# A change to a kernel

A Trainium2 kernel in raw Bass. Each change is traced through the code before it is run; then its result is given, and at the end why.

## The inputs

The reference program's inputs, by name, type and shape:

~~~text
x: float32 [16, 128, 256]
ctx_1024: float32 [16, 128, 256]
L0_xattn_w_q: float32 [256, 256]
L0_xattn_w_kv: float32 [256, 32]
L0_xattn_w_concat: float32 [256, 256]
L0_ffn_attn_nw: float32 [256]
L0_ffn_attn_nb: float32 [256]
L0_ffn_wg: float32 [256, 8]
L0_ffn_inter_w: float32 [8, 256, 1024]
L0_ffn_inter_b: float32 [8, 1024]
L0_ffn_output_w: float32 [8, 1024, 256]
L0_ffn_output_b: float32 [8, 256]
L0_ffn_res_inter_w: float32 [256, 1024]
L0_ffn_res_inter_b: float32 [1024]
L0_ffn_res_output_w: float32 [1024, 256]
L0_ffn_res_output_b: float32 [256]
L0_ffn_res_coef: float32 [256, 2]
~~~

## The kernel

This version passes the check below. Parts that the changes do not touch are left out, as marked.

~~~python
import concourse.bass as bass
from concourse import mybir
from contextlib import ExitStack
def xattn_moe_ffn_kernel(nc, x, ctx, w_q, w_kv, w_c, nw, nb, wg, inter_w, inter_b, output_w, output_b,
                         res_inter_w, res_inter_b, res_output_w, res_output_b, res_coef, out):
    f32 = mybir.dt.float32
    f32r = mybir.dt.float32r
    bf16 = mybir.dt.bfloat16
    f16 = mybir.dt.float16
    u32 = mybir.dt.uint32
    ALU = mybir.AluOpType
    ACT = mybir.ActivationFunctionType
    AX = mybir.AxisListType.X
    P = 128
    NBATCH, L, D = x.shape
    S = NBATCH * L
    DH = w_kv.shape[1] // 2
    NH = D // DH
    E, _, F = inter_w.shape
    KC = D // P
    FC = F // P
    T = 2
    UT = T * P
    U = S // UT
    CAP = -(-S // E)
    assert CAP == UT and L == P and KC == 2
    N = U + E
    REP = 6
    KS = REP * DH
    NG = E + 2
# ... lines 31 to 37 stand in the diff
    Q = 2
    SCALE = float(DH) ** -0.5
    ROW = D + 2
    R_RES, R_NW, R_NB = E * FC, E * FC + FC, E * FC + FC + KC
    NVEC = R_NB + KC
# ... lines 43 to 45 left out
    dram_q = nc.dram_tensor("dram_q", [2, REP, P, KC * UT], bf16).ap()
    dram_k = nc.dram_tensor("dram_k", [2, REP, DH, UT], bf16).ap()
    disp = nc.dram_tensor("dispatched", [E * CAP + S, ROW], f32).ap()
    PERIOD = 31.98
    OWN = [0.0, 13.94, 43.2, 72.27]
    while len(OWN) < U + 3:
        OWN.append(OWN[-1] + PERIOD)
    AT0 = {
        "load": [-119.91], "ln1": [-73.69], "xn": [-66.92], "ctxT": [-61.87], "xT": [-40.76], "kv": [-37.78],
# ... lines 55 to 61 stand in the diff
    }
    AT1 = {
        "load": [-99.9], "ln1": [-77.08], "xn": [-50.43], "ctxT": [-48.78], "xT": [-41.65], "kv": [-46.17],
# ... lines 65 to 71 stand in the diff
    }
    AT = {
        "load": [-98.82], "ln1": [-69.02], "xn": [-48.54], "ctxT": [-48.69], "xT": [-41.01], "kv": [-46.16],
# ... lines 75 to 81 stand in the diff
    }
    EARLY = 0.01
    LAG_PE = {
        "core": [0.73], "gate": [0.42], "loc": [-0.73], "A": [-0.31], "B": [0.15], "PV": [-2.25], "part": [-0.7],
        "up": [-0.84], "down": [0.35], "oT": [1.52], "proj": [-0.17], "M": [-0.55], "q": [1.44], "kv": [0.6],
        "vt": [0.11], "xT": [-2.08], "ctxT": [1.42], "ein": [-2.8], "vec": [0.06],
    }
    LAG_ACT = {
        "core": [-0.0], "gw": [-2.2], "B": [0.0], "PV": [-2.27], "up": [0.13], "oT": [0.4], "M": [-1.84],
        "q": [0.97], "kv": [-0.05], "xT": [-2.06], "ctxT": [-0.92], "qmid": [-1.83], "ein": [-0.62],
        "ws1": [-1.12], "small": [3.84], "ws2": [-0.1],
    }
    LAG_DVE = {
        "core": [-0.6], "gate": [0.07], "loc": [0.0], "A": [0.0], "gw": [-2.85], "o": [-0.98], "proj": [-0.12],
        "M": [0.24], "vt": [0.0], "ln1": [0.85], "ln2": [0.1], "down": [-0.19], "ein": [0.11], "qrest": [-4.34],
        "small": [0.0], "vec": [0.0], "up": [1.48], "ws2": [-0.56], "xn": [-1.24], "qlast": [0.27], "ws1": [1.13],
    }
    LAG_POOL = {
        "core": [4.74], "gw": [-6.04], "kv": [-5.51], "ln1": [-3.91], "ln2": [-11.39], "xn": [-12.06],
        "bias": [-5.5], "down": [0.38], "qlast": [-0.2], "end": [-0.84], "small": [-0.06], "ws1": [1.57],
    }
    LAG_SP = {
        "load": [-4.81], "kspill": [-5.64], "qspill": [-0.35], "gather": [13.54], "M": [3.71], "wload": [0.2],
        "ein": [1.22], "down": [7.99], "zero": [3.09], "late": [0.29], "w1load": [-0.02], "end": [-0.43],
        "small": [0.55], "w2load": [0.66],
# ... lines 107 to 113 stand in the diff
        "period": 15.24, "up": [-3.77, -0.32, 1.13, 3.86],
        "down": [5.66, 9.32, 11.73, 12.18, 16.23, 16.4, 19.42, 19.48], "ein": [12.14], "first": [-2.36],
        "ws1": [-23.93, -23.41], "ws2": [-2.27, -1.67], "w1load": [31.31], "w2load": [47.77],
    }
    steps = []
    def add(time, *step):
        steps.append((time, len(steps), step))
    add(-200, "small")
    add(LOADS["late"][0], "late")
    add(LOADS["vec"][0], "vec")
# ... lines 124 to 130 stand in the diff
        add(max(OWN[u] + at["kspill"][0], free), "kspill", u)
        for i, phase in enumerate(at["qspill"]):
            add(max(OWN[u] + phase, free + 0.1 * (i + 1)), "qspill", u, i)
        for i in range(T):
            add(max(OWN[u] + at["gather"][i], free + 0.5 + 0.1 * i), "gather", u, i)
        for i in range(T - HALVES[u], T):
            add(OWN[u] + at["M"][i], "M", u, i + HALVES[u] - T)
        for kind in ("A", "B", "PV", "part", "o"):
            for i, phase in enumerate(at[kind]):
                add(OWN[u] + phase, kind, u, i)
        weighed = max(OWN[u + 1] + at["gw"][0] if u + 1 < U else 0, OWN[u] + at["loc"][0] + 0.1)
        add(weighed, "gw", u)
        add(max(OWN[u + 1] + at["bias"][0], weighed + 0.1), "bias", u)
        for c, phase in enumerate(at["up"]):
            add(OWN[u + 1] + phase, "up", u, c)
        for i, phase in enumerate(at["down"]):
            t, q = divmod(i, 4)
# ... lines 148 to 157 stand in the diff
        for i, phase in enumerate(EXPERT["down"]):
            add(own + phase, "down", U + e, i // 4, i % 4)
# ... lines 160 to 168 stand in the diff
    with ExitStack() as ex:
        def sb(name, shape, dt, stack=ex):
            return stack.enter_context(nc.sbuf_tensor(name, shape, dt))
        ident = sb("ident", [P, P], f32)
# ... lines 173 to 176 left out
        desc = sb("desc", [P, T, E], f32)
# ... lines 178 to 181 left out
        resb = sb("resb", [P, D], f32)
        rbias = sb("rbias", [P, D], f32)
        xs = sb("xs", [P, NBATCH, D], f32)
# ... lines 185 to 189 left out
        va2 = sb("va2", [P, NBATCH, 2], f32)
        yy = sb("yy", [P, NBATCH, 2], f32)
        oneplus = sb("oneplus", [P, NBATCH], f32)
        mrs = sb("mrs", [P, NBATCH], f32)
# ... lines 194 to 213 stand in the diff
        ge = sb("ge", [P, T, NG], f32)
        gkey = sb("gkey", [P, T, E], f32)
        gkm = sb("gkm", [P, T], f32)
        onehot = sb("onehot", [P, T, E], bf16)
        running = sb("running", [P, NBATCH + 1, E], bf16)
# ... lines 219 to 221 left out
        gloc = sb("gloc", [P, T, E], f32)
# ... lines 223 to 228 left out
        att = ex.enter_context(ExitStack())
        ctxs = sb("ctxs", [P, 2, T, D], f32, att)
        xn = sb("xn", [P, T, D], f32, att)
        ctxT = sb("ctxT", [P, KC, UT], f32, att)
        xT = sb("xT", [P, KC, UT], f32, att)
# ... lines 234 to 245 stand in the diff
        smax = sb("smax", [P, T, NH], f32, att)
        nmax = sb("nmax", [T * NH, 2, 2, P], bf16, att)
        p32 = sb("p32", [P, 2, HB, HB, P], f32, att)
        o_raw = sb("o_raw", [P, 2, HB, P], f32, att)
        o_rec = sb("o_rec", [P, 2, HB, HB], f32, att)
# ... lines 251 to 276 stand in the diff
            return i if u == 0 else HALVES[0] + u - 1
        def two(a):
            return a[:, :].rearrange("p (k t) -> p k t", k=KC)
        mbank = [ex.enter_context(nc.psum_tensor(f"mbank{i}", [P, 512], f32)) for i in range(2)]
        sbank = [ex.enter_context(nc.psum_tensor(f"sbank{i}", [P, 512], f32)) for i in range(2)]
        ubank = [ex.enter_context(nc.psum_tensor(f"ubank{i}", [P, 2, UT], f32)) for i in range(2)]
        pbank = [ex.enter_context(nc.psum_tensor(f"pbank{i}", [P, HB, P], f32)) for i in range(2)]
        sems = {}
        def sem(name):
            if name not in sems:
                sems[name] = ex.enter_context(nc.semaphore(name))
            return sems[name]
        RING = {"m": mbank, "s": sbank, "u": ubank, "p": pbank}
        FREED = {
# ... lines 291 to 294 left out
            "oT": ("oT_copied", lambda u: u + 1), "proj": ("x1_ready", lambda u: u + 1),
            "cT": ("ao_ready", lambda n: n + 1), "lg": ("gate_read", lambda u: u + 1),
            "loc": ("loc_read", lambda u: u + 1), "down": ("down_read", lambda n, t: T * n + t + 1),
            "A": ("a_read", lambda u, g: G * u + g + 1), "B": ("b_exp", lambda u, g: G * u + g + 1),
            "up": ("gelu_done", lambda n, c: 2 * (C2 * n + c + 1)),
            "PV": ("o_copied", lambda u, t: T * u + t + 1), "part": ("o_ready", lambda u, t: T * u + t + 1),
        }
        def uses(kind, *k):
            if kind == "vec":
                return [("m", "vec")]
            if kind in ("ctxT", "xT", "q", "kv", "vt", "M", "oT", "proj", "loc"):
                return [("m", kind) + k]
            if kind == "core":
                return [("m", "cT") + k]
            if kind == "ein":
                return [("m", "cT", U + k[0])]
            if kind == "gate":
# ... lines 312 to 323 left out
        place, before_it, held = {}, {}, {ring: [] for ring in RING}
# ... lines 325 to 334 left out
        def _(sp):
            def small():
# ... lines 337 to 346 left out
            def late():
# ... lines 348 to 352 left out
                sp.dma_start(wc[:, :, :], w_c.rearrange("(k p) n -> p k n", p=P)).then_inc(sem("wc_in"), 16)
                sp.dma_start(wg_raw[:, :, 0:E], wg.rearrange("(k p) n -> p k n", p=P)).then_inc(sem("wg_in"), 16)
                sp.dma_start(wg_raw[:, :, E:NG], res_coef.rearrange("(k p) n -> p k n", p=P))\
                  .then_inc(sem("wg_in"), 16)
                sp.dma_start(resb[:, :], res_output_b.partition_broadcast(P)).then_inc(sem("resb_in"), 16)
            def zero(b):
# ... lines 359 to 362 left out
                if b + 1 == E // 2:
                    sp.dma_start(out[S:S + 2 * CAP, :].rearrange("(t p) d -> p t d", p=P), zrow[:, :, 0:D])\
                      .then_inc(sem("acc_out"), 16)
            def load(u):
                sp.wait_ge(sem("ln1_var"), u - 1)
                sp.dma_start(xs[:, T * u:T * u + T, :], x_v[u]).then_inc(sem(f"x_in{u % 2}"), 16)
# ... lines 369 to 387 stand in the diff
            def k_spill(u):
                r = u % 2
                sp.wait_ge(sem("k_parts"), u + 1)
                if u >= 2:
                    sp.wait_ge(sem(f"stack_in{r}"), 16 * (u // 2))
                row = 0
                for parts in (3, 2, 1):
                    sp.dma_start(dram_k[r, row:row + parts].rearrange("a d t -> d a t"), kpart[:, r, 0:parts, :])\
                      .then_inc(sem(f"k_spill{r}"), 16)
                    row += parts
            def q_spill(u, i):
# ... lines 399 to 403 left out
                sp.dma_start(dram_q[r, row:row + times].rearrange("a p c -> p a c"),
                             qpart[:, r, i, :, :, :].rearrange("p t m x -> p (t m x)").unsqueeze(1)
                             .broadcast_to([P, times, T * KC * P])).then_inc(sem(f"q_spill{r}"), 16)
            def gather(u, i):
                r = u % 2
                if i == 0:
                    if u >= 2:
                        sp.wait_ge(sem("b_done"), G * (u - 1))
                    sp.wait_ge(sem(f"k_spill{r}"), 3 * 16 * (u // 2 + 1))
                    sp.dma_start(kstack[0:KS, r, :], dram_k[r].rearrange("a d t -> (a d) t")).then_inc(sem(f"stack_in{r}"), 16)
                    sp.wait_ge(sem(f"q_spill{r}"), 3 * 16 * (u // 2 + 1))
                sp.dma_start(qstack[0:KS, r, i, :, :].rearrange("r (h m) x -> r h (m x)", m=KC),
# ... lines 416 to 436 left out
            def down(n, t, q):
# ... lines 438 to 448 left out
        def _(pool):
            done = [0]
            def own(ins):
                done[0] += 1
                ins.then_inc(sem("pool_step"), 1)
                pool.wait_ge(sem("pool_step"), done[0])
            def small():
# ... lines 456 to 470 left out
                pool.memset(zrow[:, :, 0:D], 0.0).then_inc(sem("zrow_ready"), 1)
                pool.iota(zrow[:, :, D], [[P, 2 * T]], base=S, channel_multiplier=1,
                          allow_small_or_imprecise_dtypes=True).then_inc(sem("zrow_ready"), 1)
                pool.memset(zrow[:, :, D + 1], 0.0).then_inc(sem("zrow_ready"), 1)
# ... lines 475 to 479 left out
            def norm_x(u):
# ... lines 481 to 483 left out
                for t in range(T):
                    i = T * u + t
                    ins = pool.tensor_scalar(xn[:, t, :], xs[:, i, :], mv1[:, i, 0:1], rs1[:, i:i + 1],
                                             ALU.subtract, ALU.mult)
                ins.then_inc(sem("xn_ready"), 1)
            def k_parts(u):
                pool.wait_ge(sem("kv_copied"), u + 1)
                if u >= 2:
                    pool.wait_ge(sem(f"k_spill{u % 2}"), 3 * 16 * (u // 2))
# ... lines 493 to 496 left out
                pool.tensor_tensor(k[:, 2, :], kres[:, :], k[:, 1, :], ALU.subtract).then_inc(sem("k_parts"), 1)
# ... lines 498 to 503 left out
            def ln2(u):
# ... lines 505 to 516 left out
            def scatter(u):
# ... lines 518 to 522 left out
                pool.tensor_tensor(coef0[:, i:i + T], ge[:, :, E], grec[:, :, 1], ALU.mult).then_inc(sem("coef_ready"), 1)
# ... lines 524 to 526 left out
                pool.tensor_copy(core[:, u % 2, :, D], tokid[:, i:i + T]).then_inc(sem("slot_ready"), 1)
                pool.wait_ge(sem("slot_ready"), u + 1)
                if u == 0:
                    pool.wait_ge(sem("disp_zero"), 16 * (E // 2))
# ... lines 531 to 535 left out
            def bias(u):
# ... lines 537 to 539 left out
                for i in range(T * u, T * u + T):
                    own(pool.tensor_scalar(rbias[:, :], resb[:, :], coef0[:, i:i + 1], None, ALU.mult))
                    pool.tensor_tensor(xs[:, i, :], xs[:, i, :], rbias[:, :], ALU.add).then_inc(sem("xs_ready"), 1)
                    pool.wait_ge(sem("xs_ready"), i + 1)
            def down(n, t, q):
# ... lines 545 to 556 left out
            def end():
                for t in range(T):
                    pool.wait_ge(sem(f"y_out{t}"), 16 * E)
# ... lines 560 to 565 left out
        def _(pe):
            def claim(*key):
                earlier = before_it[key]
                if earlier is not None:
                    name, count = FREED[earlier[0]]
                    pe.wait_ge(sem(name), count(*earlier[1:]))
                return place[key]
            def transposes(dst, src, done):
                for kc in range(KC):
                    for t in range(T):
                        o = kc * UT + t * P
                        last = nc.tensor.transpose(dst[:, o:o + P], src[:, t, kc * P:(kc + 1) * P], ident[:, :])
                last.then_inc(sem(done), 1)
            def product(dst, w, v):
                for kc in range(len(w)):
                    last = nc.tensor.matmul(dst, w[kc], v[kc], start=(kc == 0), stop=(kc == len(w) - 1))
                return last
            def chunks(a, cols=slice(None)):
                return [a[:, kc, cols] for kc in range(KC)]
# ... lines 585 to 596 left out
            def kv(u):
# ... lines 598 to 601 left out
                product(b[0:64, 0:UT], chunks(wkv), chunks(ctxT)).then_inc(sem("kv_done"), 1)
            def q(u):
                if u == 0:
                    pe.wait_ge(sem("wq_ready"), KC)
                b = claim("q", u)
                pe.wait_ge(sem("x_copied"), u + 1)
                for m in range(KC):
                    last = product(b[:, m * UT:(m + 1) * UT], chunks(wq, slice(m * P, (m + 1) * P)), chunks(xT))
                last.then_inc(sem("q_done"), 1)
            def vt(u):
                b = claim("vt", u)
                pe.wait_ge(sem("kv_copied"), u + 1)
                for t in range(T):
                    last = nc.tensor.transpose(b[:, 32 * t:32 * t + 32], kv32[32:64, t * P:(t + 1) * P],
                                               ident[32:64, 32:64])
                last.then_inc(sem("v_done"), 1)
            def score_max(u, g):
# ... lines 619 to 624 left out
                for i in range(4):
                    last = nc.tensor.matmul(b[:, i * P:(i + 1) * P], qstack[0:KS, r, t, 4 * (g % HG) + i, :],
                                            kstack[0:KS, r, bs], start=True, stop=True)
                last.then_inc(sem("a_done"), 1)
# ... lines 629 to 647 left out
            def weigh(u, t):
# ... lines 649 to 652 left out
                b = claim("PV", u, t)
                for g in range(HB):
                    last = nc.tensor.matmul(b[32 * g:32 * g + 32, :, :], vone[:, u % 3, t, :], p32[:, n % 2, g, :, :],
                                            start=True, stop=True, tile_position=(0, 32 * g))
                last.then_inc(sem("pv_done"), 1)
            def o_part(u, t):
                n = T * u + t
                b = claim("part", u, t)
                pe.wait_ge(sem("o_copied"), n + 1)
                for i in range(HB):
                    last = nc.tensor.transpose(b[:, i, :], o_raw[:, n % 2, i, :], ident[:, :])
                last.then_inc(sem("o_turned"), 1)
            def oT(u):
                b = claim("oT", u)
                pe.wait_ge(sem("o_ready"), T * (u + 1))
                transposes(b, o_rows, "oT_done")
            def proj(u):
                if u == 0:
                    pe.wait_ge(sem("wc_in"), 16)
                b = claim("proj", u)
                pe.wait_ge(sem("oT_copied"), u + 1)
                for t in range(T):
                    last = product(b[:, t * D:(t + 1) * D], chunks(oT_s, slice(t * P, (t + 1) * P)), chunks(wc))
                last.then_inc(sem("proj_done"), 1)
            def cT(u):
                b = claim("cT", u)
                pe.wait_ge(sem("core_ready"), u + 1)
                transposes(b, core[:, u % 2, :, 0:D], "cT_done")
            def lg(u):
                if u == 0:
                    pe.wait_ge(sem("wg_in"), 32)
# ... lines 684 to 690 stand in the diff
                b = claim("loc", u)
                if u == 0:
                    pe.wait_ge(sem("route_const"), 5)
                pe.wait_ge(sem("onehot_ready"), u + 1)
                for t in range(T):
                    o = b[:, t * E:(t + 1) * E]
                    nc.tensor.matmul(o, tri[:, :], onehot[:, t, :], start=True, stop=False)
                    last = nc.tensor.matmul(o, ones[:, :], running[:, T * u + t, :], start=False, stop=True)
                last.then_inc(sem("loc_done"), 1)
            def ein(e):
                b = claim("cT", U + e)
# ... lines 702 to 753 stand in the diff
                     "M": max_rows, "B": scores_T, "PV": weigh, "part": o_part, "oT": oT, "proj": proj, "core": cT, "gate": lg,
                     "loc": loc, "ein": ein, "up": up, "down": down}
            for step in order(LAG_PE):
# ... lines 757 to 759 left out
        def _(act):
            def copy(dst, src, scale=1.0):
                return nc.scalar.activation(dst, src, ACT.Copy, scale=scale)
            def small():
                act.wait_ge(sem("wq_in"), 16)
                for kc in range(KC):
                    copy(wq[:, kc, :].rearrange("p (m d h) -> p m d h", m=KC, d=DH),
                         wq_raw[:, kc, :].rearrange("p (h m d) -> p m d h", m=KC, d=DH)).then_inc(sem("wq_ready"), 1)
            def ctx_copy(u):
# ... lines 769 to 771 left out
                copy(ctxT[:, :, :], two(place["ctxT", u])).then_inc(sem("ctx_copied"), 1)
            def x_copy(u):
                act.wait_ge(sem("xT_done"), u + 1)
                if u >= 1:
                    act.wait_ge(sem("q_done"), u)
                copy(xT[:, :, :], two(place["xT", u])).then_inc(sem("x_copied"), 1)
            def kv_copy(u):
                act.wait_ge(sem("kv_done"), u + 1)
                if u >= 1:
                    act.wait_ge(sem("k_parts"), u)
                    act.wait_ge(sem("v_done"), u)
                copy(kv32[:, :], place["kv", u][0:64, 0:UT]).then_inc(sem("kv_copied"), 1)
            def q_first(u):
                act.wait_ge(sem("q_done"), u + 1)
                if u >= 2:
                    act.wait_ge(sem(f"q_spill{u % 2}"), 3 * 16 * (u // 2))
                copy(qpart[:, u % 2, 0, :, :, :], by_batch(place["q", u])).then_inc(sem("q_hi"), 1)
            def q_second(u):
                act.wait_ge(sem("q_resid"), u + 1)
                copy(qpart[:, u % 2, 1, :, :, :], qres[:, :, :, :]).then_inc(sem("q_mid"), 1)
            def max_rows(u, i):
# ... lines 793 to 801 left out
                copy(nmax[0:rows, n % 2, 0, :], place["M", u, i][0:rows, 0:P], -1.0).then_inc(sem("m_hi"), 1)
            def scores_T(u, g):
# ... lines 804 to 807 left out
                scores = place["B", u, g][:, :].rearrange("p (h t) -> p h t", h=HB)
                nc.scalar.activation(p32[:, (k // HB) % 2, g % HB, :, :], scores, ACT.Exp, scale=SCALE)\
                    .then_inc(sem("b_exp"), 1)
            def o_copy(u, t):
# ... lines 812 to 815 left out
                copy(o_raw[:, n % 2, :, :], place["PV", u, t][:, :, :]).then_inc(sem("o_copied"), 1)
            def oT(u):
                act.wait_ge(sem("oT_done"), u + 1)
                if u >= 1:
                    act.wait_ge(sem("proj_done"), u)
                copy(oT_s[:, :, :], two(place["oT", u])).then_inc(sem("oT_copied"), 1)
            def affine(n):
# ... lines 823 to 855 stand in the diff
                act.wait_ge(sem("gate_read"), u + 1)
                if u >= 1:
                    act.wait_ge(sem("slot_ready"), u)
                nc.scalar.activation(ge[:, :, :], gd[:, u % 2, :, :], ACT.Exp).then_inc(sem("gate_exp"), 1)
            def up(n, c):
                i = C2 * n + c
                act.wait_ge(sem("up_done"), i + 1)
                if n >= 2 and c == 0:
                    act.wait_ge(sem("down_done"), T * (n - 1))
                for j in range(2):
                    f = 2 * c + j
# ... lines 867 to 877 stand in the diff
            for step in order(LAG_ACT):
                if step[0] in calls:
                    calls[step[0]](*step[1:])
        @block.vector
        def _(dve):
            V = nc.vector
            done = [0]
            def own(ins):
                done[0] += 1
                ins.then_inc(sem("dve_step"), 1)
# ... lines 888 to 890 left out
            def small():
# ... lines 892 to 896 left out
                own(V.memset(kstack[KS:KS + 2, :, :], 1.0))
            def vectors():
                dve.wait_ge(sem("vec_done"), 1)
                V.tensor_copy(vecT[:, :], place["vec",][:, 0:NVEC]).then_inc(sem("vec_ready"), 1)
            def norm_stats(mv, u):
                for i in range(T * u, T * u + T):
                    n = own(V.bn_stats(stats[:, i, :], xs[:, i, :]))
                after(n)
                for i in range(T * u, T * u + T):
                    n = own(V.bn_aggr(mv[:, i, :], stats[:, i, :]))
                after(n)
            def ln1(u):
                c = slice(T * u, T * u + T)
                dve.wait_ge(sem(f"x_in{u % 2}"), 16 * (u // 2 + 1))
                norm_stats(mv1, u)
                V.tensor_scalar(va1[:, c], mv1[:, c, 1], 1e-5, None, ALU.add).then_inc(sem("ln1_var"), 1)
            def norm_x(u):
# ... lines 914 to 918 left out
                for t in range(T):
                    i = T * u + t
                    ins = V.tensor_scalar(xn[:, t, :], xs[:, i, :], mv1[:, i, 0:1], rs1[:, i:i + 1],
                                          ALU.subtract, ALU.mult)
                ins.then_inc(sem("xn_ready"), 1)
# ... lines 924 to 935 left out
            def vt(u):
                dve.wait_ge(sem("v_done"), u + 1)
# ... lines 938 to 969 left out
            def proj(u):
                c = slice(T * u, T * u + T)
                dve.wait_ge(sem("proj_done"), u + 1)
                V.tensor_tensor(xs[:, c, :], xs[:, c, :], place["proj", u][:, :].rearrange("p (t d) -> p t d", t=T),
                                ALU.add).then_inc(sem("x1_ready"), 1)
            def ln2(u):
                c = slice(T * u, T * u + T)
                dve.wait_ge(sem("x1_ready"), u + 1)
# ... lines 978 to 981 left out
            def normed(u):
# ... lines 983 to 985 left out
                for t in range(T):
                    i = T * u + t
                    ins = V.tensor_scalar(core[:, u % 2, t, 0:D], xs[:, i, :], mv2[:, i, 0:1], yy[:, i, 1:2],
                                          ALU.subtract, ALU.mult)
                ins.then_inc(sem("core_ready"), 1)
            def gate(u):
                if u == 0:
                    dve.wait_ge(sem("route_const"), 5)
                dve.wait_ge(sem("lg_done"), u + 1)
# ... lines 995 to 998 left out
                own(V.reduce_max(gmax[:, :, 0], L3[:, :, 0:E], AX))
                after(own(V.reduce_max(gmax[:, :, 1], L3[:, :, E:NG], AX)))
                V.tensor_tensor(d[:, :, 0:E], L3[:, :, 0:E], gmax[:, :, 0:1].broadcast_to([P, T, E]), ALU.subtract)
                V.tensor_tensor(d[:, :, E:NG], L3[:, :, E:NG], gmax[:, :, 1:2].broadcast_to([P, T, 2]),
                                ALU.subtract).then_inc(sem("gate_read"), 1)
                dve.wait_ge(sem("gate_read"), u + 1)
                after(own(V.scalar_tensor_tensor(out=gkey[:, :, :], in0=d[:, :, 0:E], scalar=0.0, in1=desc[:, :, :],
                                                 op0=ALU.is_ge, op1=ALU.mult)))
                after(own(V.reduce_max(gkm[:, :], gkey[:, :, :], AX)))
                if u >= 1:
                    dve.wait_ge(sem("loc_done"), u)
                after(own(V.tensor_tensor(onehot[:, :, :], desc[:, :, :],
                                          gkm[:, :].unsqueeze(2).broadcast_to([P, T, E]), ALU.is_equal)))
                i = T * u
                after(own(V.tensor_tensor(running[:, i + 1, :], running[:, i, :], onehot[:, 0, :], ALU.add)))
                V.tensor_tensor(running[:, i + 2, :], running[:, i + 1, :], onehot[:, 1, :], ALU.add)\
                    .then_inc(sem("onehot_ready"), 1)
                after(own(V.tensor_scalar(gbase[:, :], gkm[:, :], -float(CAP), float(E * CAP), ALU.mult, ALU.add)))
                own(V.tensor_tensor(gbase[:, :], gbase[:, :], past[:, i:i + T], ALU.subtract))
            def place_rows(u):
# ... lines 1019 to 1021 left out
                b = place["loc", u][:, 0:T * E].rearrange("p (t e) -> p t e", t=T)
                V.tensor_tensor(gloc[:, :, :], b, onehot[:, :, :], ALU.mult).then_inc(sem("loc_read"), 1)
                dve.wait_ge(sem("loc_read"), u + 1)
                after(own(V.reduce_sum(gl[:, :], gloc[:, :, :], AX)))
                own(V.tensor_scalar(gkeep[:, u % 2, :], gl[:, :], float(CAP), None, ALU.is_lt))
                after(own(V.tensor_tensor(gs0[:, :], gbase[:, :], gl[:, :], ALU.add)))
                after(own(V.tensor_tensor(gs1[:, :], gs0[:, :], gkeep[:, u % 2, :], ALU.mult)))
                V.tensor_tensor(slot[:, i:i + T], gs1[:, :], past[:, i:i + T], ALU.add).then_inc(sem("placed"), 1)
            def gate_weight(u):
                if u >= 1:
                    dve.wait_ge(sem("slot_ready"), u)
                dve.wait_ge(sem("gate_exp"), u + 1)
# ... lines 1034 to 1057 stand in the diff
                    .then_inc(sem("h_low"), 1)
            def down(n, t, q):
                if q < 3:
                    return
                dve.wait_ge(sem("down_done"), T * n + t + 1)
                b = place["down", n, t][:, 0:D]
                if n < U:
# ... lines 1065 to 1067 left out
                    V.scalar_tensor_tensor(out=xs[:, i, :], in0=b, scalar=coef0[:, i:i + 1], in1=xs[:, i, :],
                                           op0=ALU.mult, op1=ALU.add).then_inc(sem("down_read"), 1)
                else:
# ... lines 1071 to 1073 left out
                    V.tensor_tensor(ytmp[:, t, :], b, outb[:, e % EIN, :], ALU.add).then_inc(sem("down_read"), 1)
                    dve.wait_ge(sem("down_read"), T * n + t + 1)
                    if e >= 2:
                        dve.wait_ge(sem(f"y_out{t}"), 16 * (e - 1))
                    V.tensor_scalar(yrow[:, e % 2, t, :], ytmp[:, t, :], drow[:, e % EIN, t, D + 1:ROW], None, ALU.mult)\
# ... lines 1079 to 1085 stand in the diff
_INS = ['x', 'ctx_1024', 'L0_xattn_w_q', 'L0_xattn_w_kv', 'L0_xattn_w_concat', 'L0_ffn_attn_nw', 'L0_ffn_attn_nb',
        'L0_ffn_wg', 'L0_ffn_inter_w', 'L0_ffn_inter_b', 'L0_ffn_output_w', 'L0_ffn_output_b', 'L0_ffn_res_inter_w',
        'L0_ffn_res_inter_b', 'L0_ffn_res_output_w', 'L0_ffn_res_output_b', 'L0_ffn_res_coef']
def kernel(**inputs):
# ... lines 1090 to 1095 left out
    for name in _INS:
        a = _np.ascontiguousarray(inputs[name])
        arrays[f"in_{name}"] = a
        args.append(nc.dram_tensor(f"in_{name}", a.shape, _mybir.dt.from_np(a.dtype), kind="ExternalInput").ap())
    nb, l, d = inputs['x'].shape
    args.append(nc.dram_tensor("out_rows", (nb * l + 512, d), _mybir.dt.float32, kind="ExternalOutput").ap())
# ... lines 1102 to 1104 left out
~~~

## The check

Each version is built for the chip and then run in the instruction-level simulator with its race detector on. The run must end, and the outputs must be finite and agree with the reference within bounds. A version can fail by a data race, a semaphore race, a deadlock, NaN or inf, wrong values, a read of memory that it has not written, or a refusal by the build. The simulator fills memory that was never written with NaN and refuses most reads of bytes that still belong to an earlier tile. The race detector takes semaphore waits and drains, with what follows from them, as order. Queue order serves between TensorE's matmuls and transposes, except in the row-tile case below; on another engine it does not order a compute instruction's write after an earlier compute instruction's read, whatever the distance. It also counts as data races, when nothing orders them, two engines on one PSUM bank and 32-partition quadrant, reads included; two matmuls from different row tiles of one tiling mode into one bank and quadrant; and two Pool instructions in which different Q7 cores both read or both write the same 16 partitions, the cores being counted from each operand's start partition. A wait on an engine's compute instruction covers its earlier compute instructions. Most reads of SBUF or PSUM bytes last written under another tensor's name are refused, padding included.

## Change 1, to the kernel above

~~~diff
--- before.py
+++ after.py
@@ -31,7 +31,6 @@
     G = 4 * T
     HG = NH // 4
     C2 = FC // 2
-    NAO = 3
     HB = 4
     SETS = 3
     EIN = 4
@@ -55,7 +54,7 @@
         "q": [-37.65], "qrest": [-53.3], "qmid": [-31.37], "qlast": [-43.18], "vt": [-33.29],
         "A": [-19.71, -19.41, -18.63, -18.06, -14.2, -13.73, -13.19, -12.7], "M": [-16.08, -10.47],
         "B": [-3.01, -1.34, 0.02, 1.16, 3.92, 6.11, 7.33, 7.47], "PV": [13.34, 14.75], "part": [13.72, 18.14],
-        "o": [12.33, 18.77], "oT": [18.34], "proj": [21.97], "ln2": [23.68], "core": [29.26], "gate": [37.04],
+        "o": [12.33, 18.77], "oT": [18.34], "proj": [21.97], "ln2": [23.68], "core": [29.26], "low": [31.46], "gate": [37.04],
         "loc": [40.13], "gw": [5.47], "bias": [20.36], "up": [22.72, 22.83, 25.28, 25.52],
         "down": [0.08, 0.92, 1.12, 2.02, 7.51, 10.4, 27.63, 33.31], "kspill": [-40.85],
         "qspill": [-47.2, -43.78, -37.85], "gather": [-34.62, -27.72],
@@ -65,7 +64,7 @@
         "q": [-41.51], "qrest": [-34.66], "qmid": [-32.41], "qlast": [-35.07], "vt": [-26.61],
         "A": [-20.85, -19.33, -16.89, -15.46, -13.8, -12.92, -12.2, -9.8], "M": [-14.17, -7.15],
         "B": [-0.81, -0.55, 3.91, 6.76, 7.64, 7.93, 9.18, 11.76], "PV": [10.48, 16.52], "part": [11.77, 16.16],
-        "o": [13.66, 16.3], "oT": [15.2], "proj": [21.39], "ln2": [21.88], "core": [23.49], "gate": [26.68],
+        "o": [13.66, 16.3], "oT": [15.2], "proj": [21.39], "ln2": [21.88], "core": [23.49], "low": [25.69], "gate": [26.68],
         "loc": [37.79], "gw": [-84.69], "bias": [-23.66], "up": [17.7, 21.79, 22.62, 24.43],
         "down": [-2.72, -1.63, 2.04, 2.67, 8.58, 11.01, 13.67, 16.13], "kspill": [-26.77],
         "qspill": [-33.14, -29.81, -29.17], "gather": [-40.06, -39.06],
@@ -75,7 +74,7 @@
         "q": [-41.51], "qrest": [-33.13], "qmid": [-33.77], "qlast": [-41.58], "vt": [-26.61],
         "A": [-15.15, -14.49, -13.28, -12.38, -11.64, -10.76, -9.82, -8.5], "M": [-14.17, -7.15],
         "B": [-2.27, -0.78, 4.44, 5.28, 7.24, 7.88, 8.53, 9.31], "PV": [10.68, 15.83], "part": [15.88, 16.79],
-        "o": [16.26, 17.05], "oT": [16.02], "proj": [20.14], "ln2": [20.2], "core": [22.63], "gate": [27.75],
+        "o": [16.26, 17.05], "oT": [16.02], "proj": [20.14], "ln2": [20.2], "core": [22.63], "low": [24.83], "gate": [27.75],
         "loc": [40.36], "gw": [-84.32], "bias": [-22.57], "up": [17.41, 21.5, 22.14, 26.14],
         "down": [-3.91, -1.52, 1.85, 2.78, 6.17, 12.14, 13.12, 15.62], "kspill": [-25.95],
         "qspill": [-34.54, -33.37, -31.71], "gather": [-39.81, -38.61],
@@ -107,7 +106,7 @@
     }
     LOADS = {
         "late": [-158.95], "vec": [21.72], "zero": [-0.17, 2.25, 6.33, 40.44],
-        "weights": [35.21, 40.56, 51.4, 69.68, 96.21],
+        "weights": [20.0, -17.0, 24.0], "ws1": [30.0, 31.5], "ws2": [33.0, 34.5],
     }
     HALVES = [T] + [1] * (U - 1)
     EXPERT = {
@@ -124,7 +123,7 @@
     for u in range(U):
         at = (AT0, AT1, AT)[min(u, 2)]
         for kind in ("load", "ln1", "xn", "ctxT", "xT", "kv", "q", "qrest", "qmid", "qlast", "vt", "oT", "proj", "ln2",
-                     "core", "gate", "loc"):
+                     "core", "low", "gate", "loc"):
             if kind != "load" or u >= 2:
                 add(OWN[u] + at[kind][0], kind, u)
         free = OWN[u - 2] + 14.6 if u >= 2 else -100
@@ -148,10 +147,18 @@
             add(OWN[u + 1] + PERIOD + (phase if u >= 2 else at["down"][4 * t] + EARLY * q), "down", u, t, q)
     for b in range(E // 2):
         add(LOADS["zero"][b], "zero", b)
-    for e, (own, phase) in enumerate(zip((0, 3, 4, U - 1), LOADS["weights"])):
+    for e, (own, phase) in enumerate(zip((0, U - 1, U - 1), LOADS["weights"])):
         add(OWN[own] + phase, "wload", e - 1)
-    for e in range(E):
+    for kind in ("ws1", "ws2"):
+        for q, phase in enumerate(LOADS[kind]):
+            add(OWN[0] + phase, kind, -1, q)
+    for e in range(-1, E):
         own = OWN[U + 1] + EXPERT["period"] * (e + 1)
+        if e + SETS < E:
+            for kind in ("w1load", "w2load"):
+                add(own + EXPERT[kind][0], kind, e + SETS)
+        if e < 0:
+            continue
         add(OWN[U + 1] + EXPERT["first"][0] if e == 0 else own - EXPERT["ein"][0], "ein", e)
         for c, phase in enumerate(EXPERT["up"]):
             add(own + phase, "up", U + e, c)
@@ -160,9 +167,6 @@
         for kind in ("ws1", "ws2"):
             for q, phase in enumerate(EXPERT[kind]):
                 add(own + phase, kind, e, q)
-        if e + SETS < E:
-            for kind in ("w1load", "w2load"):
-                add(own + EXPERT[kind][0], kind, e + SETS)
     add(1e6, "end")
     def order(lag):
         return [step for _, _, step in sorted((place + lag.get(step[0], [0.0])[0], n, step) for place, n, step in steps)]
@@ -194,20 +198,20 @@
         coef0 = sb("coef0", [P, NBATCH], f32)
         slot = sb("slot", [P, NBATCH], u32)
         core = sb("core", [P, 2, T, ROW], f32)
+        ao = sb("ao", [P, 2, KC, UT], f32)
+        aoh = sb("aoh", [P, 2, KC, UT], f32r)
+        aol = sb("aol", [P, 2, KC, UT], f32r)
+        hh = sb("hh", [P, 2, FC, UT], f32r)
         first = ex.enter_context(ExitStack())
-        ao = sb("ao", [P, NAO, KC, UT], f32, first)
         h = sb("h", [P, 2, FC, UT], f32, first)
-        w1e = [sb(f"w1e{i}", [P, KC, F], f32, first) for i in range(2)]
-        w2e = [sb(f"w2e{i}", [P, FC, D], f32, first) for i in range(2)]
+        w1r = sb("w1r", [P, KC, F], f32, first)
+        w2r = sb("w2r", [P, FC, D], f32, first)
         first.close()
-        aol = sb("aol", [P, NAO, KC, UT], f32r)
         hl = sb("hl", [P, 2, FC, UT], f32r)
-        w1l = [sb(f"w1l{i}", [P, KC, F], f32r) for i in range(2)]
-        w2l = [sb(f"w2l{i}", [P, FC, D], f32r) for i in range(2)]
-        yrow = sb("yrow", [P, 2, T, D], f32)
-        ytmp = sb("ytmp", [P, T, D], f32)
-        w1r = sb("w1r", [P, KC, F], f32)
-        w2r = sb("w2r", [P, FC, D], f32)
+        w1rl = sb("w1rl", [P, KC, F], f32r)
+        w2rl = sb("w2rl", [P, FC, D], f32r)
+        w1rh = sb("w1rh", [P, KC, F], f32r)
+        w2rh = sb("w2rh", [P, FC, D], f32r)
         wg_raw = sb("wg_raw", [P, KC, NG], f32)
         gmax = sb("gmax", [P, T, 2], f32)
         gd = sb("gd", [P, 2, T, NG], f32)
@@ -234,12 +238,12 @@
         wq_raw = sb("wq_raw", [P, KC, D], f32, att)
         wq = sb("wq", [P, KC, D], f32, att)
         wkv = sb("wkv", [P, KC, 64], f32, att)
-        wc = sb("wc", [P, KC, D], f32, att)
         qres = sb("qres", [P, T, KC, P], f32, att)
         qpart = sb("qpart", [P, 2, 3, T, KC, P], bf16, att)
         kv32 = sb("kv32", [64, UT], f32, att)
         kres = sb("kres", [DH, UT], f32, att)
         kpart = sb("kpart", [DH, 2, 3, UT], bf16, att)
+        wc = sb("wc", [P, KC, D], f32, att)
         vone = sb("vone", [P, 3, T, 32], f32, att)
         qstack = sb("qstack", [KS + 2, 2, T, NH, P], bf16, att)
         kstack = sb("kstack", [KS + 2, 2, UT], bf16, att)
@@ -251,26 +255,35 @@
         o_rows = sb("o_rows", [P, T, D], f32, att)
         oT_s = sb("oT", [P, KC, UT], f32, att)
         att.close()
-        last = ex.enter_context(ExitStack())
-        w1e += [sb(f"w1e{i}", [P, KC, F], f32, last) for i in range(2, SETS)]
-        w2e += [sb(f"w2e{i}", [P, FC, D], f32, last) for i in range(2, SETS)]
-        last.close()
-        for i in range(2, SETS):
+        w1e, w2e, w1l, w2l, w1h, w2h = [], [], [], [], [], []
+        for i in range(2):
+            later = ex.enter_context(ExitStack())
+            w1e.append(sb(f"w1e{i}", [P, KC, F], f32, later))
+            w2e.append(sb(f"w2e{i}", [P, FC, D], f32, later))
+            later.close()
             w1l.append(sb(f"w1l{i}", [P, KC, F], f32r))
-        for i in range(2, SETS):
             w2l.append(sb(f"w2l{i}", [P, FC, D], f32r))
-        w1h = [sb(f"w1h{i}", [P, KC, F], f32r) for i in range(2)]
-        w2h = [sb(f"w2h{i}", [P, FC, D], f32r) for i in range(2)]
-        hh = sb("hh", [P, 2, FC, UT], f32r)
-        aoh = sb("aoh", [P, 2, KC, UT], f32r)
+            if i == 0:
+                w1h.append(sb("w1h0", [P, KC, F], f32r))
+        w2h.append(sb("w2h0", [P, FC, D], f32r))
+        w1e.append(w1r)
+        w2e.append(w2r)
+        w1l.append(w1rl)
+        w2l.append(w2rl)
+        w1h.append(w1rh)
+        w2h.append(w2rh)
         drow = sb("drow", [P, EIN, T, ROW], f32)
         rowid = sb("rowid", [P, E, T], u32)
         outb = sb("outb", [P, EIN, D], f32)
+        yrow = sb("yrow", [P, 2, T, D], f32)
+        ytmp = sb("ytmp", [P, T, D], f32)
         def part(w, q):
             step = KC * F // Q
             return w[:, :, :].rearrange("p k f -> p (k f)")[:, step * q:step * q + step]
-        def weights(n):
-            return (w1r, w2r) if n < U else (w1e[(n - U) % SETS], w2e[(n - U) % SETS])
+        def mlp(n):
+            return max(n - U, -1)
+        def arrived(w, e):
+            return (f"{w}r_in", 16) if e < 0 else (f"{w}e_in{e % SETS}", 16 * (e // SETS + 1))
         def by_batch(a):
             return a[:, :].rearrange("p (m t x) -> p t m x", m=KC, t=T)
         def max_steps(u, i):
@@ -369,19 +382,25 @@
                 sp.wait_ge(sem("ctxT_done"), u - 1)
                 sp.dma_start(ctxs[:, u % 2, :, :], ctx_v[u]).then_inc(sem(f"ctx_in{u % 2}"), 16)
             def w1load(e):
-                if e >= SETS:
+                if e >= SETS - 1:
                     sp.wait_ge(sem("up_done"), C2 * (U + e - SETS + 1))
-                w1, src = (w1r, res_inter_w) if e < 0 else (w1e[e % SETS], inter_w[e])
-                sp.dma_start(w1[:, :, :], src.rearrange("(k p) f -> p k f", p=P))\
-                  .then_inc(sem("w1r_in" if e < 0 else f"w1e_in{e % SETS}"), 16)
+                src = res_inter_w if e < 0 else inter_w[e]
+                sp.dma_start(w1e[e % SETS][:, :, :], src.rearrange("(k p) f -> p k f", p=P))\
+                  .then_inc(sem(arrived("w1", e)[0]), 16)
             def w2load(e):
-                if e >= SETS:
+                if e >= SETS - 1:
                     sp.wait_ge(sem("down_done"), T * (U + e - SETS + 1))
-                w2, src = (w2r, res_output_w) if e < 0 else (w2e[e % SETS], output_w[e])
-                sp.dma_start(w2[:, :, :], src.rearrange("(c p) d -> p c d", p=P))\
-                  .then_inc(sem("w2r_in" if e < 0 else f"w2e_in{e % SETS}"), 16)
+                src = res_output_w if e < 0 else output_w[e]
+                sp.dma_start(w2e[e % SETS][:, :, :], src.rearrange("(c p) d -> p c d", p=P))\
+                  .then_inc(sem(arrived("w2", e)[0]), 16)
             def wload(e):
-                if e == 2:
+                if e == 0:
+                    sp.wait_ge(sem("q_done"), U)
+                    sp.wait_ge(sem("v_done"), U)
+                    for r in range(2):
+                        sp.wait_ge(sem(f"q_spill{r}"), 3 * 16 * U // 2)
+                        sp.wait_ge(sem(f"k_spill{r}"), 3 * 16 * U // 2)
+                if e == 1:
                     sp.wait_ge(sem("x1_ready"), U)
                 w1load(e)
                 w2load(e)
@@ -684,7 +703,7 @@
                 b = claim("lg", u)
                 pe.wait_ge(sem("ao_ready"), u + 1)
                 for t in range(T):
-                    last = product(b[:, t * NG:(t + 1) * NG], chunks(ao[:, u % NAO, :, :], slice(t * P, (t + 1) * P)),
+                    last = product(b[:, t * NG:(t + 1) * NG], chunks(ao[:, u % 2, :, :], slice(t * P, (t + 1) * P)),
                                    chunks(wg_raw))
                 last.then_inc(sem("lg_done"), 1)
             def loc(u):
@@ -702,52 +721,33 @@
                 pe.wait_ge(sem(f"drow_in{e}"), 16)
                 transposes(b, drow[:, e % EIN, :, 0:D], "cT_done")
             def up(n, c):
-                w1 = weights(n)[0]
-                if n < U:
-                    if c == 0:
-                        pe.wait_ge(sem("ao_ready"), n + 1)
-                    if n == 0 and c == 0:
-                        pe.wait_ge(sem("w1r_in"), 16)
-                    b = claim("up", n, c)
-                    for j in range(2):
-                        f = 2 * c + j
-                        last = product(b[:, j, :], chunks(w1, slice(f * P, (f + 1) * P)), chunks(ao[:, n % NAO, :, :]))
-                else:
-                    e = n - U
-                    if c == 0:
-                        pe.wait_ge(sem("ao_low"), e + 1)
-                        pe.wait_ge(sem("w1_low"), Q * (e + 1))
-                    b = claim("up", n, c)
-                    for j in range(2):
-                        f = slice((2 * c + j) * P, (2 * c + j + 1) * P)
-                        wh, wl = chunks(w1h[e % 2], f), chunks(w1l[e % SETS], f)
-                        ah, al = chunks(aoh[:, e % 2, :, :]), chunks(aol[:, n % NAO, :, :])
-                        last = product(b[:, j, :], wh + wh + wl, ah + al + ah)
+                e = mlp(n)
+                if c == 0:
+                    pe.wait_ge(sem("ao_low"), n + 1)
+                    if n == 0 or n >= U:
+                        pe.wait_ge(sem("w1_low"), Q * (e + 2))
+                b = claim("up", n, c)
+                for j in range(2):
+                    f = slice((2 * c + j) * P, (2 * c + j + 1) * P)
+                    wh, wl = chunks(w1h[e % 2], f), chunks(w1l[e % SETS], f)
+                    ah, al = chunks(aoh[:, n % 2, :, :]), chunks(aol[:, n % 2, :, :])
+                    last = product(b[:, j, :], wh + wh + wl, ah + al + ah)
                 last.then_inc(sem("up_done"), 1)
             def down(n, t, q):
-                w2 = weights(n)[1]
-                e = n - U
+                e = mlp(n)
                 if q == 0:
                     claim("down", n, t)
-                    if n < U:
-                        pe.wait_ge(sem("gelu_done"), FC * (n + 1))
-                        if n == 0:
-                            pe.wait_ge(sem("w2r_in"), 16)
-                    else:
-                        pe.wait_ge(sem("w2_low"), Q * (e + 1))
-                if n >= U and t == 0:
-                    pe.wait_ge(sem("h_low"), C2 * e + q + 1)
+                    if n == 0 or n >= U:
+                        pe.wait_ge(sem("w2_low"), Q * (e + 2))
+                if t == 0:
+                    pe.wait_ge(sem("h_low"), C2 * n + q + 1)
                 b = place["down", n, t]
                 for f in (2 * q, 2 * q + 1):
-                    if n < U:
-                        last = nc.tensor.matmul(b[:, 0:D], h[:, n % 2, f, t * P:(t + 1) * P], w2[:, f, :],
-                                                start=(f == 0), stop=(f == FC - 1))
-                    else:
-                        hi, lo = hh[:, e % 2, f, t * P:(t + 1) * P], hl[:, n % 2, f, t * P:(t + 1) * P]
-                        wh, wl = w2h[e % 2][:, f, :], w2l[e % SETS][:, f, :]
-                        nc.tensor.matmul(b[:, 0:D], hi, wh, start=(f == 0), stop=False)
-                        nc.tensor.matmul(b[:, 0:D], hi, wl, start=False, stop=False)
-                        last = nc.tensor.matmul(b[:, 0:D], lo, wh, start=False, stop=(f == FC - 1))
+                    hi, lo = hh[:, n % 2, f, t * P:(t + 1) * P], hl[:, n % 2, f, t * P:(t + 1) * P]
+                    wh, wl = w2h[e % 2][:, f, :], w2l[e % SETS][:, f, :]
+                    nc.tensor.matmul(b[:, 0:D], hi, wh, start=(f == 0), stop=False)
+                    nc.tensor.matmul(b[:, 0:D], hi, wl, start=False, stop=False)
+                    last = nc.tensor.matmul(b[:, 0:D], lo, wh, start=False, stop=(f == FC - 1))
                 if q == 3:
                     last.then_inc(sem("down_done"), 1)
             calls = {"vec": vectors, "ctxT": tr_ctx, "xT": tr_x, "kv": kv, "q": q, "vt": vt, "A": score_max,
@@ -823,33 +823,30 @@
                 act.wait_ge(sem("cT_done"), n + 1)
                 if n == 0:
                     act.wait_ge(sem("vec_ready"), 1)
-                if n >= NAO:
-                    act.wait_ge(sem("up_done"), C2 * (n - NAO + 1))
-                    act.wait_ge(sem("lg_done"), min(n - NAO + 1, U))
+                if n >= 2:
+                    act.wait_ge(sem("ao_low"), n - 1)
+                    act.wait_ge(sem("lg_done"), min(n - 1, U))
                 for kc in range(KC):
-                    ins = nc.scalar.activation(ao[:, n % NAO, kc, :], place["cT", n][:, kc * UT:(kc + 1) * UT],
+                    ins = nc.scalar.activation(ao[:, n % 2, kc, :], place["cT", n][:, kc * UT:(kc + 1) * UT],
                                                ACT.Identity, bias=vecT[:, R_NB + kc:R_NB + kc + 1],
                                                scale=vecT[:, R_NW + kc:R_NW + kc + 1])
                 ins.then_inc(sem("ao_ready"), 1)
-                if n >= U:
-                    act.wait_ge(sem("ao_ready"), n + 1)
-                    if n >= U + 2:
-                        act.wait_ge(sem("up_done"), C2 * (n - 1))
-                    copy(aoh[:, n % 2, :, :], ao[:, n % NAO, :, :]).then_inc(sem("ao_high"), 1)
+                act.wait_ge(sem("ao_ready"), n + 1)
+                if n >= 2:
+                    act.wait_ge(sem("up_done"), C2 * (n - 1))
+                copy(aoh[:, n % 2, :, :], ao[:, n % 2, :, :]).then_inc(sem("ao_high"), 1)
             def split(e, q):
                 if q == 0:
-                    if e == 0:
-                        act.wait_ge(sem("x1_ready"), U)
-                    act.wait_ge(sem(f"w1e_in{e % SETS}"), 16 * (e // SETS + 1))
-                    if e >= 2:
+                    act.wait_ge(sem(arrived("w1", e)[0]), arrived("w1", e)[1])
+                    if e >= 1:
                         act.wait_ge(sem("up_done"), C2 * (U + e - 1))
                 copy(part(w1h[e % 2], q), part(w1e[e % SETS], q)).then_inc(sem("w1_high"), 1)
             def split2(e, q):
                 if q == 0:
                     if e == 0:
                         act.wait_ge(sem("x1_ready"), U)
-                    act.wait_ge(sem(f"w2e_in{e % SETS}"), 16 * (e // SETS + 1))
-                    if e >= 2:
+                    act.wait_ge(sem(arrived("w2", e)[0]), arrived("w2", e)[1])
+                    if e >= 1:
                         act.wait_ge(sem("down_done"), T * (U + e - 1))
                 copy(part(w2h[e % 2], q), part(w2e[e % SETS], q)).then_inc(sem("w2_high"), 1)
             def gate_exp(u):
@@ -867,11 +864,8 @@
                     col = (R_RES if n < U else (n - U) * FC) + f
                     nc.scalar.activation(h[:, n % 2, f, :], place["up", n, c][:, j, :], ACT.Gelu_apprx_tanh,
                                          bias=vecT[:, col:col + 1]).then_inc(sem("gelu_done"), 1)
-                if n >= U:
-                    if n >= U + 2 and c == 0:
-                        act.wait_ge(sem("down_done"), T * (n - 1))
-                    act.wait_ge(sem("gelu_done"), 2 * (i + 1))
-                    copy(hh[:, n % 2, 2 * c:2 * c + 2, :], h[:, n % 2, 2 * c:2 * c + 2, :]).then_inc(sem("h_high"), 1)
+                act.wait_ge(sem("gelu_done"), 2 * (i + 1))
+                copy(hh[:, n % 2, 2 * c:2 * c + 2, :], h[:, n % 2, 2 * c:2 * c + 2, :]).then_inc(sem("h_high"), 1)
             calls = {"small": small, "ctxT": ctx_copy, "xT": x_copy, "kv": kv_copy, "q": q_first, "qmid": q_second, "M": max_rows, "B": scores_T,
                      "PV": o_copy, "oT": oT, "core": affine, "ein": lambda e: affine(U + e), "gw": gate_exp, "up": up,
                      "ws1": split, "ws2": split2}
@@ -1034,24 +1028,24 @@
                 own(V.reduce_sum(gsum[:, :, 0], ge[:, :, 0:E], AX))
                 after(own(V.reduce_sum(gsum[:, :, 1], ge[:, :, E:NG], AX)))
                 V.reciprocal(grec[:, :, :], gsum[:, :, :]).then_inc(sem("gate_rec"), 1)
+            def low(n):
+                dve.wait_ge(sem("ao_high"), n + 1)
+                V.tensor_tensor(aol[:, n % 2, :, :], ao[:, n % 2, :, :], aoh[:, n % 2, :, :].bitcast(f32), ALU.subtract)\
+                    .then_inc(sem("ao_low"), 1)
             def rowids(e):
                 dve.wait_ge(sem(f"drow_in{e}"), 16)
                 V.tensor_copy(rowid[:, e, :], drow[:, e % EIN, :, D]).then_inc(sem("rowid_ready"), 1)
-                dve.wait_ge(sem("ao_high"), e + 1)
-                a = ao[:, (U + e) % NAO, :, :]
-                V.tensor_tensor(aol[:, (U + e) % NAO, :, :], a, aoh[:, e % 2, :, :].bitcast(f32), ALU.subtract).then_inc(sem("ao_low"), 1)
+                low(U + e)
             def split1(e, q):
-                dve.wait_ge(sem("w1_high"), Q * e + q + 1)
+                dve.wait_ge(sem("w1_high"), Q * (e + 1) + q + 1)
                 V.tensor_tensor(part(w1l[e % SETS], q), part(w1e[e % SETS], q), part(w1h[e % 2], q).bitcast(f32),
                                 ALU.subtract).then_inc(sem("w1_low"), 1)
             def split2(e, q):
-                dve.wait_ge(sem("w2_high"), Q * e + q + 1)
+                dve.wait_ge(sem("w2_high"), Q * (e + 1) + q + 1)
                 V.tensor_tensor(part(w2l[e % SETS], q), part(w2e[e % SETS], q), part(w2h[e % 2], q).bitcast(f32),
                                 ALU.subtract).then_inc(sem("w2_low"), 1)
             def up(n, c):
-                if n < U:
-                    return
-                i = C2 * (n - U) + c
+                i = C2 * n + c
                 dve.wait_ge(sem("h_high"), i + 1)
                 a = h[:, n % 2, 2 * c:2 * c + 2, :]
                 V.tensor_tensor(hl[:, n % 2, 2 * c:2 * c + 2, :], a, hh[:, n % 2, 2 * c:2 * c + 2, :].bitcast(f32), ALU.subtract)\
@@ -1079,7 +1073,7 @@
                         .then_inc(sem("y_ready"), 1)
             calls = {"small": small, "vec": vectors, "ln1": ln1, "xn": norm_x, "qrest": q_rest, "qlast": q_last, "vt": vt, "A": score_max, "M": max_rows, "o": o,
                      "proj": proj, "ln2": ln2, "core": normed, "gate": gate, "loc": place_rows, "gw": gate_weight,
-                     "ein": rowids, "ws1": split1, "ws2": split2, "up": up, "down": down}
+                     "ein": rowids, "low": low, "ws1": split1, "ws2": split2, "up": up, "down": down}
             for step in order(LAG_DVE):
                 if step[0] in calls:
                     calls[step[0]](*step[1:])
~~~

### Trace

1. The diff, in order.
- `NAO` goes; `ao`, `aol` turn over two slots.
- A "low" step joins AT0/AT1/AT after "core".
- `LOADS["weights"]` has three entries; "ws1"/"ws2" steps exist for e = -1, and `w1load`/`w2load` for e+3 start from e = -1.
- SBUF: `ao`, `aoh`, `aol`, `hh` are separate; `h`, `w1r`, `w2r` are overlaid by `hl`, `w1rl`, `w2rl`; `w1rh`, `w2rh` are new; `wc` moves later; `w1e0`, `w2e0`, `w1h0`, `w1e1`, `w2e1`, `w2h0`, `drow`, `rowid`, `outb`, `yrow`, `ytmp` lie over the attention tensors.
- Set 2 is `w1r`/`w2r`; `mlp`, `arrived` replace `weights`.
- The load waits change; PE `up`/`down` use split operands for every n.
- ACT `affine`, `split`, `split2`, `up` and DVE `low`, `split1`, `split2`, `up` follow, with shifted counts.

2. Shapes. Four "zero" entries give E = 8, so U = 8; four "up" chunks give FC = 8, C2 = 4, F = 1024. Eight "A" entries give HG = 4, NH = 16, DH = 16, KS = 96. A weight tensor is 8192 B per partition.

3. Space. Before the attention region the new tensors take 4096·3 + 16384·2 + 16384 + 16384 = 77824 B, equal to the old 55296 + 6144 + 16384. The attention tensors take about 74240 B; the overlay takes 67712 B, where the old one took about 82000 B. The total shrinks.

4. Do index tricks name the right tensors for e = -1? `-1 % 3 = 2` and `-1 % 2 = 1`: `w1e[2]` is `w1r`, `w1l[2]` is `w1rl`, `w1h[1]` is `w1rh`. After `first.close()`, `hl`, `w1rl`, `w2rl` take exactly the offsets of `h`, `w1r`, `w2r`, so each subtraction is in place, element on element. Names match: DVE reads `w1r` part q before writing `w1rl` part q, and nothing reads `w1r` again until `w1load(2)` refills it.

5. Overlay offsets. Attention: ctxs 0, xn 4096, ctxT 6144, xT 8192, wq_raw 10240, wq 12288, wkv 14336, qres 14848, qpart 16896, kv32 23040, kres 24064, kpart 25088, wc 28160, vone 30208, qstack 30976, kstack 47360, smax 48384, nmax 48512, p32 49536, o_raw 65920. New: w1e0 0, w2e0 8192, w1h0 16384, w1e1 24576, w2e1 32768, w2h0 40960, drow 49152, outb 57472, yrow 61568, ytmp 65664.

6. Is `wload(0)` early? It runs at OWN[7]-17, before attention of u = 7 ends. It waits `q_done` 8 (xT, xn, wq done), `v_done` 8 (through `kv_copied`: ctxs, ctxT, wkv, kv32 read by PE), and both spill semaphores at 3·16·8//2 = 192, four units of three DMAs on each. The spills finish qpart; `k_parts` precedes `k_spill`, so kv32 and kres are read out. qres feeds qpart. Everything under w1e0, w2e0 is finished.

7. `split` loses its `x1_ready` wait at e = 0. `w1h0` covers qres tail, qpart, kv32 and half of kres, all in step 6's set; ACT inherits that order through `w1e_in0`. That removal is closed by `act.wait_ge(sem(arrived("w1", e)[0]), ...)`.

8. w1e1, w2e1 cover kres, kpart, wc, vone, qstack; `wload(1)` waits `x1_ready` 8, after the last proj, hence after PV and B. `w2h0` covers qstack's end, kstack, smax and most of nmax; `split2(0)` keeps `x1_ready`. drow lies on nmax's end and p32, outb on p32. The SP lines of "ein" are left out, but SP reaches ein(0) at about OWN[9]-1, behind `wload(1)` at OWN[7]+24, whose `x1_ready` wait already ordered p32 and o_raw. yrow and ytmp are written only after expert matmuls.

9. Counts. `w1_high` on DVE: Q·(e+1)+q+1 gives 1, 2 for e = -1 and 3, 4 for e = 0. PE waits `w1_low` 2 at n = 0, 4 at n = 8, 18 at n = 15, with 18 increments in all. `h_low`: 4n+q+1 against DVE's i = 4n+c; first 1, last 64. `ao_low`: n+1, from `low(0..7)` and then `rowids`, in queue order.

10. Reuse of ao slots at n = 2: `affine` waits `ao_low` 1 (low(0) done; that low waited `ao_high`, so ACT's own copy is covered too), `lg_done` 1, then `up_done` 4 before aoh. DVE writes aol after `ao_high` 3, hence after up(0). At n = 8: ao_low 7, lg_done 7, up_done 28. At n = 9: lg_done min(8, 8), up_done 32. Every reader is named.

11. h/hh/hl: at n ≥ 2, c = 0, ACT waits `down_done` T·(n-1). down needed every `h_low` of n-2, so DVE's reads are covered as well as PE's. The removed second wait was the same one. PE's lost `gelu_done` wait follows from `h_low`.

12. Weight reuse. split(1) writes w1rh after up_done 4·8, the last residual up; split2(1) after down_done 16. `w1load(2)` waits up_done 4·(8+2-3+1) = 32, `w2load(2)` down_done 16. e = 3 waits 36. The split reads of those bytes on ACT and DVE come before PE's `w1_low` and `w2_low` waits.

13. Is a queue cycle made? Around OWN[0]: SP wload(-1) 20.2; ACT split(-1) 28.9, 30.4; DVE split1 31.1, 32.6; DVE low(0) 31.5 against ACT affine 29.3; PE up(0,0) 35.8. DVE up(0,0) at 38.1 sits behind gate(0) at 37.1, whose lg is on PE at 37.5, before up(0,2) at 38.4; ubank slots are freed by ACT's gelu, not DVE. For u ≥ 2: ACT affine 22.6, PE cT 23.4, DVE core 22.0, low 24.8, PE up a period later. No cycle.

14. Tail: relative to OWN[9], SP issues w1load(2) at 31.3; ACT split(2) is at 20.7, after up(8,3) at 19.2. DVE down(8,0,3) at 27.2 stands behind split1(2). SP's `down` body is left out; the spacing repeats that of e = 0 and later, where the load keeps the same offset.

15. Operands: fp32r pairs on PE, a bitcast to fp32 on DVE, two SBUF inputs over all 128 partitions. In up, the j = 1 group's start clears the bank's bits only after j = 0 is complete, as the Trainium skill's rule on `first_mm` requires. Three products with high and low parts keep accuracy.

16. Weighing: nothing found fails. The riskiest access is the early DMA into w1e0/w2e0 over live attention bytes, closed by the `q_done`, `v_done` and spill waits in `wload`; next come the unprinted SP lines. A pass is the forecast.

Verdict before the run: it passes the check (chance of passing: 83 in 100).

### Result

The version deadlocked.

~~~text
DeadlockException: Deadlock detected!
simulate(): machine quiescent with 10 timeline(s) still parked — deadlock:
  Core 0: DVE waits for ACT, ACT waits for PE, PE waits for DVE.
  Core 0: DVE is stuck at I-4944 (TensorTensor, kernel.py:1045): w2_high (Sem221) is 1 and must be >= 2. ACT I-4004 (Activation, kernel.py:762) would add 1, but comes 2 instructions after I-4002, where ACT is stuck; 16 more instructions would add to it.
  Core 0: ACT is stuck at I-4002 (EventSemaphore, just before kernel.py:762): m_done (Sem195) is 3 and must be >= 4. PE I-1285 (Matmult, kernel.py:652) would add 1, but comes 1 instruction after I-1284, where PE is stuck; 5 more instructions would add to it.
  Core 0: PE is stuck at I-1284 (EventSemaphore, just before kernel.py:652): q_resid (Sem191) is 3 and must be >= 4. DVE I-4949 (TensorTensor, kernel.py:922) would add 1, but comes 3 instructions after I-4944, where DVE is stuck; 4 more instructions would add to it.
  Core 0: PL is stuck at I-463 (TensorTensor, kernel.py:526): ln2_var (Sem176) is 1 and must be >= 2. DVE I-4960 (TensorScalarPtr, kernel.py:974) would add 1, but comes 10 instructions after I-4944, where DVE is stuck; 6 more instructions would add to it.
  Core 0:
~~~

## Trying a fix

DVE is parked in `split2(-1, 1)`, waiting for `w2_high` 2. ACT's half sorts at 34.5 - 0.1 = 34.4, behind `max_rows` of unit 2 at 43.2 - 7.15 - 1.84 = 34.21, which needs `m_done` 4. PE's "M" waits for `q_resid` 4, likely the release of unit 3's "q" bank in a left-out `FREED` line. DVE gives it in "qrest" of unit 3 at 72.27 - 33.13 - 4.34 = 34.80, behind its own split half at 34.5 - 0.56 = 33.94. The added phase 34.5 in `LOADS["ws2"]` closes this cycle. The message is cut after five of ten timelines. A repair must put ACT's half before 34.21. Moving that one phase also keeps DVE's order; delaying it would need a fresh place on both queues.

~~~diff
--- before.py
+++ after.py
@@ -107,5 +107,5 @@
     LOADS = {
         "late": [-158.95], "vec": [21.72], "zero": [-0.17, 2.25, 6.33, 40.44],
-        "weights": [20.0, -17.0, 24.0], "ws1": [30.0, 31.5], "ws2": [33.0, 34.5],
+        "weights": [20.0, -17.0, 24.0], "ws1": [30.0, 31.5], "ws2": [33.0, 34.0],
     }
     HALVES = [T] + [1] * (U - 1)
~~~

With 34.0, ACT's second half sorts at 33.9, before "M" at 34.21, and waits only for `w2r_in` and earlier ACT work. On DVE it sorts at 33.44, still between "A" at 33.38 and 34.70, so only one pair of ACT steps changes places. No count or byte moves. The later "up", "low" and expert steps show no further cycle, but the first deadlock may hide a fault there or behind left-out lines. Chance of passing: 79 in 100.

The patched version passed the check.

The run confirms that the cycle is gone; no chip ran the patched version. The patch cures the fault and keeps the whole change. It shows neither the bank release, guessed from left-out lines, nor that the schedule has slack elsewhere. "must put ACT's half before 34.21" is false: phase 36.0 would put DVE's half at 35.44, behind "qrest", and leave ACT's, at 35.9, in its old place behind "M" (not run). So "delaying it would need a fresh place on both queues" is false too: only DVE's half would change places. "five of ten timelines" should be four.

## Why change 1 failed

The rule is queue order: an engine that runs its instructions in order cannot reach a producer behind a parked wait. Before the change the splits began at e = 0, near `OWN[U + 1]`, behind all the attention "M" and "qrest" steps, so none could stand between them.

A chip would hang too: the Trainium skill states that ScalarE and VectorE are strict FIFO and that matmuls stay in program order, and lists unsatisfiable waits as a cause of hangs.

The trace in hindsight. Step 13 went wrong: "No cycle." It placed `split(-1)`, `split1`, `low`, `gate` and `up`, but never the `ws2` steps at 33.0 and 34.5. For other units it compared only "core" and "low", and put PE "up" a period later. It did not ask which attention steps of u = 2 or u = 3 fall near 34, although `OWN` is 43.2 and 72.27 there and many attention phases are negative, some by tens.

Phase plus lag, all printed, would have shown both dangerous pairs: ACT "M" just ahead of ACT "ws2", and DVE "ws2" ahead of DVE "qrest". The step between PE's "M" and `q_resid` rests on ring placement, part of which is left out. Still, the printed `mbank` pair, with "q" and "M" sharing ring "m", and "q" of u = 3 at 32.2 on PE before "M" at 35.5 made it the question to ask.

Step 9's counts are right, but a reachable count does not show that the producer can be reached. Step 16 then ranked a DMA overlay as the main risk and missed the queues.

To carry over. When a step that hands data from one in-order engine to another is inserted into a software-pipelined schedule, place it at phase plus lag on both queues and list its neighbours from every unit in flight. Then ask whether anything queued ahead of the producer needs, directly or through other engines or a bank claim, something queued behind the consumer.
